# Group-normalised causal pixel attention with residual, softmax sums range-checked

A Trainium2 kernel in Tile, and a series of changes to it. Each change is traced through the code, then its result is given.

`unshifted` runs `B * N + 1` visits, with `N` = 10 (two channel groups, five `VISITS` each). A visit issues `scores` for its own block and `values` for the visit before it. The lists `at`, `beside` and `after` add loads, normalisation, projections, key sums and finishing steps at fixed visits, and `in_turn` interleaves the `beside` chains on the vector engine. The tensor engine fills PSUM, the scalar engine copies most of it out, Pool masks and folds key sums with accumulating DMAs, and the vector engine adds keys, inverts sums and finishes outputs, which SP stores, except the very last part, which goes out on the scalar engine's queue. Under `tc.manual_schedule` the code's order is the issue order; Tile's tracking of tile accesses supplies the waits, and a few explicit semaphores (`bank_free`, `begun`, `arrived`) supply the rest.

## The inputs

The reference program's inputs, by name, type and shape:

~~~text
x: float32 [32, 256, 32, 32]
L0_conv_q_w: float32 [256, 256]
L0_conv_q_b: float32 [256]
L0_conv_kv_w: float32 [512, 256]
L0_conv_kv_b: float32 [512]
~~~

## The kernel

This version passes the check below. Parts that the changes do not touch are left out, as marked.

~~~python
import math
from contextlib import ExitStack
import concourse.bass as bass
import concourse.tile as tile
from concourse import mybir
from concourse.masks import make_identity
from concourse._compat import with_exitstack
F32 = mybir.dt.float32
I32 = mybir.dt.int32
AF = mybir.ActivationFunctionType
ALU = mybir.AluOpType
AX = mybir.AxisListType
ENG = mybir.EngineType
PSUM = bass.MemoryType.PSUM
P = 128
HD = 32
CPG = 8
HALF = 512
MASKED = -10000.0
LOWEST = -1.0e30
SUM_MIN = 1.0e-20
SUM_MAX = 1.0e20
HALFBANK = HALF // 2
SHORT = 3 * P
ROW = 64
KEYS = 64
# ... lines 27 to 36 left out
):
    nc = tc.nc
    B, C, H, W = x.shape
    S = H * W
    NG = C // P
    NB = S // P
    NH = S // HALF
    BPH = HALF // P
    SCALE = 1.0 / math.sqrt(HD)
    const = ctx.enter_context(tc.tile_pool(name="const", bufs=1))
    x_in = x.rearrange("b (g p) h w -> b p g (h w)", p=P)
    x_out = out.rearrange("b (g p) h w -> b p g (h w)", p=P)
    ident = const.tile([P, P], F32, name="ident")
    make_identity(nc, ident)
    ones = const.tile([P, 1], F32, name="ones")
    nc.gpsimd.memset(ones, 1.0)
    power = const.tile([P, NG], F32, name="power")
    nc.gpsimd.memset(power, -0.5)
    pick = const.tile([P, HD], F32, name="pick")
    nc.gpsimd.memset(pick, 1.0)
    avg = const.tile([P, P // CPG, CPG], F32, name="avg")
    nc.gpsimd.memset(avg, 1.0 / CPG)
    nc.gpsimd.affine_select(
        out=avg, in_=avg, pattern=[[-CPG, P // CPG], [0, CPG]],
        compare_op=ALU.is_ge, fill=0.0, base=0, channel_multiplier=1,
    )
    nc.gpsimd.affine_select(
        out=avg, in_=avg, pattern=[[CPG, P // CPG], [0, CPG]],
        compare_op=ALU.is_ge, fill=0.0, base=CPG - 1, channel_multiplier=-1,
    )
    avg = avg.rearrange("p a b -> p (a b)")
    in_range = const.tile([P, ROW], F32, name="in_range")
    nc.gpsimd.memset(in_range, 1.0)
    inv_last = const.tile([P, 4, HALF // HD], F32, name="inv_last")
    place = const.tile([P, 1], mybir.dt.uint32, name="place")
    nc.gpsimd.iota(place, pattern=[[0, 1]], base=0, channel_multiplier=1)
    group_of = const.tile([P, 1], mybir.dt.uint32, name="group_of")
    nc.vector.tensor_scalar(group_of, place, 3, None, ALU.logical_shift_right)
    eps = const.tile([P, 1], F32, name="eps")
    nc.gpsimd.memset(eps, 1e-5)
    wT = const.tile([P, NG, 3 * C], F32, name="wT")
    qk_bias = const.tile([P, 2, NG], F32, name="qk_bias")
    v_bias_col = const.tile([P, NG], F32, name="v_bias_col")
    def unshifted():
        live = {}
        bank_free = [tc.alloc_semaphore(f"bank_free_{k}") for k in range(2)]
        begun = tc.alloc_semaphore("begun")
        xpool = tc.alloc_tile_pool(name="xpool", bufs=4)
        def load_part(b, g, cols):
            if (g, cols.start) == (0, 0):
                live["x", b] = xpool.tile([P, NG, S], F32, tag="x", name=f"x_{b}")
            nc.sync.dma_start(out=live["x", b][:, g, cols], in_=x_in[b, :, g, cols])
        def load(b):
            width = S if b else HALF
            for g in range(NG):
                for at in range(0, S, width):
                    load_part(b, g, slice(at, at + width))
        load(0)
        work = tc.alloc_tile_pool(name="work", bufs=2)
        qkpool = tc.alloc_tile_pool(name="qkpool", bufs=2)
        epool = tc.alloc_tile_pool(name="epool", bufs=3)
        small = tc.alloc_tile_pool(name="small", bufs=2)
        dram = tc.alloc_tile_pool(name="dram", bufs=2, space=bass.MemoryType.DRAM)
        ps_s = tc.alloc_tile_pool(name="ps_s", bufs=2, space=PSUM)
        ps_t = tc.alloc_tile_pool(name="ps_t", bufs=1, space=PSUM)
        ps_o = tc.alloc_tile_pool(name="ps_o", bufs=1, space=PSUM)
        pools = [xpool, work, qkpool, epool, small, dram, ps_s, ps_t, ps_o]
        def lone(name):
            return ps_o.tile([P, HALF], F32, tag="acc", name=name)
        def room(name):
            at = live.pop("room", None)
            if at is None:
                at = ps_s.tile([P, 2, HALF], F32, tag="sT", name=name)
                live["room"] = at
                return at[:, 0, :]
            return at[:, 1, :]
        def load_weights(junk):
            arrived = live["arrived"] = tc.alloc_semaphore("arrived")
            nc.scalar.activation(junk, live["x", 0][:, 0, HALF : HALF + 1], AF.Identity)
            nc.scalar.sem_inc(arrived, 1)
            nc.sync.wait_ge(arrived, 1)
            for n, w in enumerate((q_w, kv_w[0:C], kv_w[C : 2 * C])):
                live["wn", n] = epool.tile([P, 4, SHORT], F32, tag=f"eh{n}", bufs=1, name=f"wn_{n}")[:, :NG, :C]
                nc.sync.dma_start(out=live["wn", n], in_=w.rearrange("(o p) c -> p o c", p=P))
            nc.sync.dma_start(out=qk_bias[:, 0, :], in_=q_b.rearrange("(g p) -> p g", p=P))
            nc.sync.dma_start(out=qk_bias[:, 1, :], in_=kv_b[0:C].rearrange("(g p) -> p g", p=P))
            nc.sync.dma_start(out=v_bias_col, in_=kv_b[C : 2 * C].rearrange("(g p) -> p g", p=P))
        def turn_weights(n):
            wn = live["wn", n]
            pt = ps_s.tile([P, 2, HALF], F32, tag="sT", name=f"wt_{n}")
            for cc in range(NG):
                for o in range(NG):
                    nc.tensor.transpose(pt[:, cc, o * P : (o + 1) * P], wn[:, o, cc * P : (cc + 1) * P], ident)
            nc.scalar.copy(wT[:, :, n * C : (n + 1) * C], pt[:, :, :C])
        def keep_busy(n, width=P):
            pt = ps_s.tile([P, 2, HALF], F32, tag="sT", name="busy")
            for _ in range(n):
                nc.tensor.matmul(pt[:width, 0, :width], lhsT=ident[:, :width], rhs=ident[:, :width], start=True, stop=True)
        def product(out, lhsT, rhs, start=True, stop=True, more=1):
            for c in range(P // HD):
                part, n = slice(HD * c, HD * (c + 1)), more if c == 0 else 1
                width = rhs.shape[-1] // n
                for k in range(n):
                    cols = slice(k * width, (k + 1) * width)
                    nc.tensor.matmul(
                        out[part, cols], lhsT=lhsT[:, part], rhs=rhs[:, cols], start=start, stop=stop, skip_group_check=True
                    )
        def blocks(tokens, s, turned=False):
            of = tokens.rearrange("p (n t) -> p n t", t=P)[:, s::2, :]
            return of[:, :, ::-1] if turned else of
        def norm_channels(b, g):
            if g == 0:
                live["mv", b] = small.tile([P, NG, 2], F32, tag="mv", name=f"mv_{b}")
                live["st", b] = small.tile([P, NG, NH * 6], F32, tag="st", bufs=1, name=f"st_{b}")
            st = live["st", b][:, g, :].rearrange("p (c s) -> p c s", c=NH)
            def one(c):
                nc.vector.bn_stats(st[:, c, :], live["x", b][:, g, c * HALF : (c + 1) * HALF])
            steps = [lambda c=c: one(c) for c in range(NH)]
            if b == 0:
                steps.append(lambda: nc.vector.bn_aggr(live["mv", b][:, g, :], st))
            return steps
        def norm_gather(b):
            n = NH * 6
            each = live["each", b] = dram.tile([P, NG * n], F32, tag="st", name=f"each_{b}")
            nc.sync.dma_start(out=each, in_=live.pop(("st", b)).rearrange("p g s -> p (g s)"))
        def norm_spread(b):
            n = NH * 6
            eight = small.tile([P, HALF], F32, tag="turned", name=f"eight_{b}")[:, : CPG * NG * n]
            live["eight", b] = eight.rearrange("p (c g s) -> p c g s", c=CPG, g=NG)
            nc.gpsimd.indirect_dma_start(
                eight, None, live["each", b].rearrange("(m c) s -> m (c s)", c=CPG),
                bass.IndirectOffsetOnAxis(ap=group_of[:, 0:1], axis=0),
            )
        def norm_groups(b):
            mv = live["mv", b]
            mean = live["minus_mean", b] = small.tile([P, NG], F32, tag="mean", name=f"mean_{b}")
            rstd = live["rstd", b] = small.tile([P, NG], F32, tag="rstd", name=f"rstd_{b}")
            return [lambda g=g: nc.vector.bn_aggr(mv[:, g, :], live["eight", b][:, :, g, :]) for g in range(NG)] + [
                lambda: nc.vector.tensor_scalar(mean, mv[:, :, 0], -1.0, None, ALU.mult),
                lambda: nc.vector.tensor_scalar(rstd, mv[:, :, 1], 1e-5, None, ALU.add),
            ]
        def norm_mean(b):
            mv = live["mv", b]
            pm = lone(f"pm_{b}")
            product(pm[:, :NG], avg, mv[:, :, 0])
            live["dev", b] = small.tile([P, NG], F32, tag="dev", bufs=1, name=f"dev_{b}")
            nc.vector.tensor_sub(live["dev", b], mv[:, :, 0], pm[:, :NG])
            mean = small.tile([P, NG], F32, tag="mean", name=f"mean_{b}")
            nc.scalar.activation(mean, pm[:, :NG], AF.Identity, scale=-1.0)
            live["minus_mean", b] = mean
        def norm_deviation(b):
            mv, dev = live["mv", b], live["dev", b]
            nc.vector.tensor_mul(dev, dev, dev)
            nc.vector.tensor_add(dev, dev, mv[:, :, 1])
        def norm_variance(b):
            pv = lone(f"pv_{b}")
            product(pv[:, :NG], avg, live.pop(("dev", b)))
            rstd = small.tile([P, NG], F32, tag="rstd", name=f"rstd_{b}")
            live["rstd", b] = rstd
            nc.vector.tensor_scalar_add(rstd, pv[:, :NG], 1e-5)
        def norm_rstd(b):
            rstd = live["rstd", b]
            nc.gpsimd.tensor_tensor(rstd, rstd, power, ALU.pow)
            if b == 0:
                return
            live["shift", b] = small.tile([P, NG], F32, tag="shift", name=f"shift_{b}")
            nc.gpsimd.tensor_tensor(live["shift", b], live["minus_mean", b], rstd, ALU.mult)
        def norm_apply(b, hf, g, which=(0, 1)):
            if (g, which[0]) == (0, 0):
                live["xn", b, hf] = work.tile([P, NG, HALF], F32, tag="xn", bufs=2, name=f"xn_{b}_{hf}")
            xn, xt = live["xn", b, hf][:, g, :], live["x", b][:, g, hf * HALF : (hf + 1) * HALF]
            rstd = live["rstd", b][:, g : g + 1]
            for s in which:
# ... lines 210 to 212 left out
                elif b == 0:
                    nc.vector.tensor_scalar(to, of, live["minus_mean", b][:, g : g + 1], rstd, ALU.add, ALU.mult)
                else:
                    nc.scalar.activation(to, of, AF.Identity, bias=live["shift", b][:, g : g + 1], scale=rstd)
        def project_qk(b, g, n, hf, bank=room):
            key = ("qk"[n], b, g)
            if hf == 0:
                live[key] = qkpool.tile([P, S], F32, tag="qk"[n], name=f"{'qk'[n]}_{b}_{g}")
            cols = slice(hf * HALF, (hf + 1) * HALF)
            pp = bank(f"pp_{b}_{g}_{n}_{hf}")
            for cc in range(NG):
                product(
                    pp, wT[:, cc, n * C + g * P : n * C + (g + 1) * P], live["xn", b, hf][:, cc, :],
                    start=cc == 0, stop=cc == NG - 1, more=2 if (g, n, cc) == (0, 0, NG - 1) else 1,
                )
            nc.scalar.activation(
                live[key][:, cols], pp, AF.Identity, bias=qk_bias[:, n, g : g + 1], scale=(SCALE, 1.0)[n],
            )
        def project_v(b, n, bank=room):
            if n == 0:
                live["v", b] = work.tile([P, NB, C], F32, tag="v", name=f"v_{b}")
            pp = bank(f"ppv_{b}_{n}").rearrange("p (s c) -> p s c", c=C)
            hf, at = divmod(2 * n * P, HALF)
            for s in range(2):
                tokens = slice(at + s * P, at + (s + 1) * P)
                for cc in range(NG):
                    product(
                        pp[:, s, :], live["xn", b, hf][:, cc, tokens], wT[:, cc, 2 * C : 3 * C], start=cc == 0, stop=cc == NG - 1,
                    )
            nc.scalar.copy(live["v", b][:, 2 * n : 2 * n + 2, :], pp)
        def projections(b):
            def qk(n, g, hf, *bank):
                return lambda: project_qk(b, g, n, hf, *bank)
            def v(n, *bank):
                return lambda: project_v(b, n, *bank)
            early = [lone] if b == 0 else []
            return [
                qk(0, 0, 0, *early), qk(1, 0, 0), qk(0, 0, 1, *early), v(0, *early), qk(1, 0, 1), qk(0, 1, 0, lone),
                qk(1, 1, 0), v(1), v(2), v(3), qk(0, 1, 1), qk(1, 1, 1, lone),
            ]
        def both(label, kb, first, width, at=0):
            return [(label, c, at, kb, first, width) for c in (0, KEYS)]
        def row(kb, blocks, more=()):
            return [
                ("o", 0, 0, kb + 1, (kb + 1) * P, KEYS), ("o", KEYS, 0, kb + 1, (kb + 1) * P, P),
                ("e", 0, KEYS, kb, kb * P, blocks * P),
                ("e", KEYS, P, kb, kb * P + KEYS, blocks * P - KEYS),
            ] + list(more)
# ... lines 261 to 302 left out
        def score(b, g, to, op):
            j, c, _, at, kb, first, width = op
            rows = slice(HD * j, HD * (j + 1))
            return nc.tensor.matmul(
                to[c : c + KEYS, at : at + width], lhsT=live["k", b, g][rows, kb * P + c : kb * P + c + KEYS],
                rhs=live["q", b, g][rows, first : first + width], start=True, stop=True, skip_group_check=True,
            )
        def select(to, of, odd):
            nc.gpsimd.affine_select(
                out=to, in_=of, pattern=[[0, 4], [(1, -1)[odd], P]], compare_op=ALU.is_gt, fill=0.0, base=0,
                channel_multiplier=(-1, 1)[odd],
            )
        def mask(b, g, i):
            e, eh = live["e", b, g, "L", i], live["e", b, g, "H", i]
            if i == 0:
                select(e[:, :, :P], e[:, :, :P], 0)
                nc.gpsimd.memset(e[0:1, :, 0:1], 1.0)
                select(eh[:, :, :P], eh[:, :, :P], 1)
            elif i < 4:
                square = epool.tile([P, 4, 2 * P], F32, tag="d", bufs=3, name=f"diagonal_{b}_{g}_{i}")
                live["e", b, g, "D", i] = square
                for s in range(2):
                    select(square[:, :, s * P : (s + 1) * P], eh[:, :, (1 - s) * KEYS : (3 - s) * KEYS], s)
        def scores(b, v):
# ... lines 327 to 331 left out
            e = epool.tile([P, 4, HALF], F32, tag="e0" if i < 2 else "e", bufs=4 if i < 2 else 3, name=f"e_{name}")
            eh = epool.tile([P, 4, SHORT], F32, tag=f"eh{(b * N + v) % 3}", bufs=1, name=f"eh_{name}")
            heads = [sooner, [j for j in range(4) if j not in sooner]]
            banks = [ps_s.tile([P, 2, HALF], F32, tag="sT", name=f"sT_{name}_{a}") for a in range(2)]
            tri = ps_t.tile([P, 3 * HALF], F32, tag="tri", name=f"tri_{name}")
# ... lines 337 to 372 left out
        def tile_of(b, g, at):
            kind, i, cols = at
            return live["e", b, g, kind, i][:, :, cols]
        def values(b, v, part):
            g, i = divmod(v, len(VISITS))
            hf, *parts = PRODUCTS[i]
            total = sum(map(len, parts))
            for n, (at, kb, of) in enumerate(parts[part], part * len(parts[0])):
                first, last = FIRST[hf] == i and n == 0, LAST[hf] == i and n == total - 1
                if first:
                    live["acc"] = lone(f"acc_{b}_{g}_{hf}")
                acc, e = live["acc"], tile_of(b, g, at)
                for j in range(4):
                    h = 4 * g + j
                    nc.tensor.matmul(
                        acc[HD * j : HD * (j + 1), of], lhsT=live["v", b][:, kb, h * HD : (h + 1) * HD],
                        rhs=e[:, j, :], start=first, stop=last, skip_group_check=True,
                    )
            if part and LAST[hf] == i:
                if (b, g, hf) == (B - 1, NG - 1, NH - 1):
                    live["num", b, NH * g + hf] = acc
                else:
                    num = work.tile([P, HALF], F32, tag="num", bufs=8, name=f"num_{b}_{g}_{hf}")
                    nc.scalar.copy(num, acc)
                    live["num", b, NH * g + hf] = num
        def add_keys(b, v):
            g, i = divmod(v, len(VISITS))
            def one(to, at):
                to = tile_of(b, g, to)
                nc.vector.tensor_add(to, to, tile_of(b, g, at))
            hf = PRODUCTS[i][0]
            if LAST[hf] == i:
                live["sum", b, g, hf] = live["e", b, g, "L", hf]
            return [lambda pair=pair: one(*pair) for pair in ADDS[i]]
        def in_turn(chains):
            chains = [list(c) for c in chains]
            while any(chains):
                for c in chains:
                    if c:
                        c.pop(0)()
        def fold(b, n, rows):
            total = live["sum", b, *divmod(n, NH)]
            if (n, rows) == (1, HD):
                nc.gpsimd.drain()
            if (n, rows) == (1, 2 * HD):
                nc.gpsimd.wait_ge(begun, b + 1)
            nc.gpsimd.dma_start(out=total[:rows], in_=total[rows : 2 * rows], accum_op=ALU.add)
        def stack(b, n):
            if n == 0:
                live["folded", b] = work.tile([P, 4, HALF], F32, tag="folded", bufs=1, name=f"folded_{b}")
            total = live.pop(("sum", b, *divmod(n, NH)))
            nc.sync.dma_start(out=live["folded", b][n * HD : (n + 1) * HD], in_=total[:HD])
        def sum_folded(b, heads):
            if heads.start == 0:
                live["rows", b] = small.tile([P, ROW], F32, tag="rows", name=f"rows_{b}")
            def turn(j):
                live["turned", j] = small.tile([P, HALF], F32, tag="turned", name=f"turned_{b}_{j}")
                nc.vector.transpose(live["turned", j], live["folded", b][:, j, :])
            def reduce(j):
                nc.vector.tensor_reduce(
                    live["rows", b][:, j * HALF // HD : (j + 1) * HALF // HD],
                    live.pop(("turned", j)).rearrange("p (k r) -> p k r", r=HD), AX.X, ALU.add,
                )
            return [lambda j=j, f=f: f(j) for f in (turn, reduce) for j in heads]
        def sum_keys(pd, e, of, start=True, stop=True):
            for j in range(4):
                nc.tensor.matmul(
                    pd[HD * j : HD * (j + 1), of], lhsT=pick, rhs=e[:, j, :],
                    start=start, stop=stop, skip_group_check=True,
                )
        def sums(n, parts, more=True):
            start = ("pd", n) not in live
            if start:
                live["pd", n] = room(f"pd_{n}")
            for k, (at, of) in enumerate(parts):
                sum_keys(
                    live["pd", n], tile_of(B - 1, n // NH, at), of, start and k == 0, k == len(parts) - 1 and not more
                )
            if n == 3:
                live["den", n] = live["pd", n]
            elif not more:
                live["den", n] = small.tile([P, HALF], F32, tag="den", bufs=2, name=f"den_{n}")
                nc.scalar.copy(live["den", n], live["pd", n])
        def check(rows, least, most):
            nc.vector.scalar_tensor_tensor(in_range, rows, least, in_range, ALU.is_ge, ALU.mult)
            nc.vector.scalar_tensor_tensor(in_range, rows, most, in_range, ALU.is_le, ALU.mult)
        def invert(b, between=lambda: None):
            rows = live["rows", b]
            if b == B - 2:
                check(rows, SUM_MIN, SUM_MAX)
            inv = small.tile([P, ROW], F32, tag="inv", name=f"inv_{b}")
            nc.vector.reciprocal(inv, rows)
            between()
            turned = small.tile([P, ROW], F32, tag="inv_turned", name=f"inv_turned_{b}")
            nc.vector.transpose(turned, inv)
            if "inverses" not in live:
                live["inverses"] = dram.tile([B - 1, 2, 4, 2, HALF], F32, tag="inv", bufs=1, name="inverses")
            spread = live["spread", b] = live["inverses"][b]
            nc.sync.dma_start(
                out=spread.rearrange("a n j (m c) -> (n j m) a c", c=HD), in_=turned.rearrange("p (a c) -> p a c", a=2),
            )
        def gather_inverses():
            n = (B - 2) * ROW
            live["gathered"] = xpool.tile([P, NG, S], F32, tag="x", name="gathered").rearrange("p g s -> p (g s)")[:, :n]
            nc.sync.dma_start(
                out=live["gathered"],
                in_=live["inverses"][: B - 2].rearrange("b a n j q -> (b a n j q)").rearrange("(p c) -> p c", p=P),
            )
        def check_gathered():
            inv = live["gathered"]
            held = xpool.tile([P, NG, S], F32, tag="x", name="held").rearrange("p g s -> p (g s)")[:, : (B - 2) * ROW]
            nc.vector.tensor_scalar(held, inv, 1.0 / SUM_MAX, None, ALU.is_ge)
            nc.vector.scalar_tensor_tensor(held, inv, 1.0 / SUM_MIN, held, ALU.is_le, ALU.mult)
            nc.vector.tensor_reduce(in_range, held.rearrange("p (b k) -> p k b", k=ROW), AX.X, ALU.min)
        def with_scores(ahead=0):
            v = live["visit"]
            more = [n for i in range(v + 1, v + 1 + ahead) for n in PROGRAMS[i % len(VISITS)][1].values()]
            nc.sync.wait_ge(bank_free[0], live["free", 0] + more.count(0))
        def spread_inverses(b, h):
            if h == 0:
                live["rb", b] = work.tile([P, 4, HALF], F32, tag="rb", bufs=1, name=f"rb_{b}")
            nc.sync.dma_start(
                out=live["rb", b][h * HD : (h + 1) * HD],
                in_=live["spread", b][h // 2, :, h % 2, :].unsqueeze(0).broadcast_to([HD, 4, HALF]),
            )
        def invert_here(b, n, within=slice(0, HALF)):
            if ("rb", b) not in live:
                live["rb", b] = work.tile([P, 4, HALF], F32, tag="folded", bufs=1, name="rb_last")
            k = (within.stop - within.start) // HD
            turned = small.tile([P, HALF], F32, tag="turned", name=f"turned_{b}_{n}_{within.start}")[:, : k * HD]
            inv = inv_last[:, n, within.start // HD : within.stop // HD]
            return [
                lambda: nc.vector.transpose(turned, live["den", n][:, within]),
                lambda: nc.vector.reciprocal(inv, turned.rearrange("p (k r) -> p k r", r=HD)[:, :, 0]),
                lambda: nc.vector.transpose(
                    live["rb", b][:, n, within].rearrange("p (k r) -> p k r", r=HD),
                    inv.unsqueeze(2).broadcast_to([P, k, HD]),
                ),
            ]
        def finish(b, n, within=slice(0, HALF), later=None, queue=nc.sync):
            g, hf = divmod(n, NH)
            cols = slice(hf * HALF + within.start, hf * HALF + within.stop)
            num, rb, xt = live["num", b, n], live["rb", b][:, n, within], live["x", b]
            num = num[:, within]
            start, count = within.start // P, (within.stop - within.start) // P
            def add(s):
                nc.vector.scalar_tensor_tensor(
                    blocks(rb, s), blocks(num, s, (start + s) % 2 == 1), v_bias_col[:, g : g + 1],
                    blocks(xt[:, g, cols], s), ALU.add, ALU.add,
                )
            def end():
                if cols.start == 0:
                    nc.vector.tensor_copy(rb[:, 0:1], xt[:, g, 0:1])
                send = lambda: queue.dma_start(out=x_out[b, :, g, cols], in_=rb)
                if later is None:
                    send()
                else:
                    later(send)
            parts = min(count, 2)
            return [lambda: nc.vector.tensor_mul(num, num, rb)] + [lambda s=s: add(s) for s in range(parts - 1)] + [
                lambda: (add(parts - 1), end())
            ]
        def end_last(b):
            both = [slice(0, HALF - P), slice(HALF - P, HALF)]
            in_turn([invert_here(b, 3, part) for part in both])
            last = inv_last.rearrange("p n k -> p (n k)")
            bounds = [small.tile([P, ROW], F32, tag=tag, name=f"{tag}_last") for tag in ("rows", "inv")]
            nc.gpsimd.tensor_scalar(bounds[0], last, 1.0 / SUM_MAX, None, ALU.is_ge)
            nc.gpsimd.tensor_scalar(bounds[1], last, 1.0 / SUM_MIN, None, ALU.is_le)
            pc = room("pc")
            for n, part in enumerate([in_range] + bounds):
                nc.tensor.matmul(pc[0:1, :ROW], lhsT=ones, rhs=part, start=n == 0, stop=n == 2)
            count = const.tile([1, 1], F32, name="count")
            nc.scalar.activation(pc[0:1, :ROW], pc[0:1, :ROW], AF.Identity, accum_out=count)
            inside = const.tile([1, 1], I32, name="inside")
            nc.scalar.copy(inside, count)
            in_turn([finish(b, 3, part, queue=nc.sync if part.start == 0 else nc.scalar) for part in both])
            return inside
        Q = lambda a, b: slice(int(a * P), int(b * P))
        WHOLE = "1s0 2s1 3s2 0L 2L 1L 3L W 0s0 1s1 W 2s2"
        VISITS = [
            (0, 0, both("s", 1, P, 3 * P), (0, 2), WHOLE),
            (0, HALF, row(2, 2), (2, 3), "2e2 1e1 3La 0e0 0o0 3Lb 2L 1L 0L W 3e2 3o2 2e1 W 1o0 2o1 1e0"),
            (
                1, HALF, row(4, 1, both("x", 5, 6 * P, P + KEYS, P + KEYS)), (2, 3),
                "1e1 2x2 0x0 3Lb 0o0 1x1 2Lb 0e0 3La 1Lb 2La W 0Lb 3o2 1La 3x2 W 2o1 0La 2e1 1o0 3e2 1e0 2x1",
            ),
            (
                2, HALF, row(6, 2, both("x", 5, 7 * P + KEYS, KEYS, 2 * P + KEYS)), (0, 1),
                "3x2 1o0 2o1 0Lb 1e0 2e1 3e2 1Lb 3o2 0La 2Lb 1La 3Lb W 0o0 2La 0e0 3La 1e1 0x0 W 2e2 2x2 1x1",
            ),
            (3, HALF, both("s", 4, 5 * P, 3 * P), (0, 2), WHOLE),
        ]
        N = NG * len(VISITS)
        PROGRAMS = [program(i) for i in range(len(VISITS))]
        PRODUCTS = [
# ... lines 569 to 586 left out
        FIRST, LAST = (0, 2), (1, 4)
        ADDS = [
# ... lines 589 to 603 left out
        WHOLE_OF = [(("L", n % NH, Q(0, 4)), Q(0, 4)) for n in range(NG * NH)]
        FIRST_ROWS = [(("H", 0, Q(0, 3)), Q(1, 4)), (("D", 1, Q(0, 2)), Q(2, 4)), (("H", 1, Q(1.5, 2.5)), Q(3, 4))]
        SECOND = [(("L", 2, Q(0, 4)), Q(0, 4)), (("H", 2, Q(1.5, 3)), Q(2, 3.5))]
        THIRD = [
# ... lines 608 to 610 left out
        FOURTH = [(("D", 3, Q(0, 2)), Q(2, 4)), (("L", 4, Q(0, 4)), Q(0, 4)), (("H", 4, Q(0, 3)), Q(1, 4))]
        at, after, beside = {}, {}, {}
        def when(i, f, where=at):
            where.setdefault(i, []).append(f)
        def prepare(b, whens):
            for n, f in zip(whens, [
                lambda: norm_channels(b, 0), lambda: norm_channels(b, 1), lambda: norm_gather(b), lambda: norm_spread(b),
                lambda: norm_groups(b), lambda: norm_rstd(b),
            ] + [lambda hf=hf, g=g: norm_apply(b, hf, g) for hf, g in ((0, 0), (0, 1), (1, 0))]
              + [lambda s=s: norm_apply(b, 1, 1, (s,)) for s in range(2)]):
                if n is None:
                    in_turn([f() or []])
                elif isinstance(n, tuple):
                    n[1].setdefault(n[0], []).insert(len(beside.get(n[0], ())) if n[1] is beside else 0, f)
                else:
                    when(n, f, after)
        def between():
            for chain in live["chains"]:
                if chain:
                    chain.pop(0)()
                    return
        PROJECT = (-5, -4, -2, -3, 0, 1, 1, -1, 2, 4, 3, 6)
        PREPARE = (-13, -12, -10, -10, -9, -8, -7, -6, -4, -4, -3)
        SUMS = (4, 6, 8, 11)
        STACK = (6, 9, 11, 14)
        LOAD = 5
        SPREAD = (1, 1, 3, 4)
        FINISH = (N + 11, N + 11, N + 12, N + 13)
        every = range(4)
        ALIGN = 52, 0, 16
        with tc.manual_schedule(engines={ENG.PE, ENG.Activation, ENG.DVE, ENG.Pool, ENG.SP}):
            junk = small.tile([P, 1], F32, tag="most", name="junk")
# ... lines 643 to 649 left out
            for g in range(NG):
                in_turn([norm_channels(0, g)])
            norm_mean(0)
            keep_busy(6, HD)
            odd = work.tile([P, 4, HALF], F32, tag="folded", bufs=1, name="less_mean")[:, 0, :]
# ... lines 655 to 660 left out
            if B > 1:
                nc.scalar.sem_inc(live["arrived"], 1)
                nc.sync.wait_ge(live["arrived"], 2)
                load(1)
            for _ in range(ALIGN[2]):
                nc.sync.drain()
            norm_deviation(0)
            norm_variance(0)
# ... lines 669 to 686 left out
            for b in range(B):
                first, last = b * N, b == B - 1
                if b >= 1:
                    for n, f in zip(PROJECT, projections(b)):
                        when(first + n, f)
                if b >= 2:
                    for n in range(NG * NH):
                        cols = slice(n % NH * HALF, (n % NH + 1) * HALF)
                        v = max(first - 2 * N + LOAD, 0)
                        if n % NH == 0:
                            when(v, lambda n=n: with_scores(n // NH))
                        when(v, lambda b=b, n=n, cols=cols: load_part(b, n // NH, cols))
                    prepare(b, [
                        (first + n, {5: at}.get(k, beside)) if k in (0, 1, 4, 5) else first + n for k, n in enumerate(PREPARE)
                    ])
                if not last:
                    for n in every:
                        v = first + SUMS[n]
                        when(v, lambda b=b, n=n: fold(b, n, 2 * HD), at if n == 0 else after)
                        when(v + 1, lambda b=b, n=n: fold(b, n, HD), after)
                        when(first + STACK[n], lambda b=b, n=n: stack(b, n), at if n else after)
                    late = b == B - 2
                    v = first + N + (4 if late else 5)
                    when(v, lambda b=b: sum_folded(b, every[:2]), beside)
                    when(v + 1, lambda b=b: sum_folded(b, every[2:]), beside)
                    when(v + 2, lambda b=b: invert(b, between))
                    for n in every:
                        at_visit = v + 2 + (0 if late else SPREAD[n])
                        if not late and n > 1:
                            when(at_visit, with_scores)
                        when(at_visit, lambda b=b, n=n: spread_inverses(b, n))
                    for n in every:
                        v = first + (N + 8 + n // 2 if late else FINISH[n])
                        later = None if late else lambda send, first=first, v=v, n=n: when(*((first + 2 * N + 3, send) if n < 2 else (v + 1, send, after)))
                        when(v, lambda b=b, n=n, later=later: finish(b, n, later=later), beside)
                else:
                    if B > 2:
                        when(first + 4, gather_inverses)
                        when(first + 5, check_gathered, after)
                    when(first + 4, lambda: sums(0, WHOLE_OF[:1], False), after)
                    when(first + 5, lambda: sums(1, WHOLE_OF[1:2] + THIRD + FOURTH, False), after)
                    when(first + 7, lambda: sums(2, WHOLE_OF[2:3] + FIRST_ROWS, False), after)
                    for n, v in enumerate((6, 7, 8)):
                        when(first + v, lambda b=b, n=n: in_turn([invert_here(b, n)]), after)
                        when(first + v, lambda b=b, n=n: in_turn([finish(b, n)]), after)
            for i in range(B * N + 1):
                live["visit"] = i
                live.pop("room", None)
                if i < B * N:
                    scores(*divmod(i, N))
                b, v = divmod(i - 1, N)
                if i == B * N:
                    sums(3, FOURTH, False)
                live["chains"] = [f() for f in beside.pop(i, ())]
                if i:
                    values(b, v, 0)
                for f in at.pop(i, ()):
                    f()
                if i:
                    values(b, v, 1)
                    adds = [add_keys(b, v)] if b < B - 1 or v < 3 else []
                    in_turn(adds + live["chains"])
                if i == B * N - 1:
                    sums(3, WHOLE_OF[3:] + SECOND + THIRD)
                for f in after.pop(i, ()):
                    f()
            assert not at and not after and not beside
            inside = end_last(B - 1)
        for p in reversed(pools):
            p.release()
        for ins in nc.cur_bb.bb.instructions:
            if "TilePoolBoundary op=release" in ins.concise():
                tc.declare_no_dep(ins, group="first", reason="exponentials behind them are waited for")
        return inside
    def shifted():
        with ExitStack() as inner:
            pool = inner.enter_context(tc.tile_pool(name="g_pool", bufs=1))
            ps = inner.enter_context(tc.tile_pool(name="g_ps", bufs=1, space=PSUM))
            v_bias = pool.tile([P, C], F32, name="v_bias")
            nc.sync.dma_start(out=v_bias, in_=kv_b[C : 2 * C].rearrange("(o c) -> o c", o=1).broadcast_to([P, C]))
            masked_bias = pool.tile([P, 1], F32, name="masked_bias")
            nc.gpsimd.memset(masked_bias, MASKED)
            hidden_i = pool.tile([P, NB], I32, name="hidden_i")
            nc.gpsimd.iota(hidden_i, pattern=[[-P, NB]], base=S, channel_multiplier=-1)
            hidden = pool.tile([P, NB], F32, name="hidden")
            nc.gpsimd.tensor_copy(hidden, hidden_i)
            mask = pool.tile([P, 2 * S], F32, name="mask")
# ... lines 774 to 778 left out
            head_rows = pool.tile([P, 4], F32, name="head_rows")
# ... lines 780 to 788 left out
            head_cols = pool.tile([P, 4 * P], F32, name="head_cols")
# ... lines 790 to 792 left out
            with tc.For_i(0, B, 1) as b:
                xt = pool.tile([P, NG, S], F32, name="g_x")
                nc.sync.dma_start(out=xt, in_=x_in[bass.ds(b, 1)].rearrange("o p g s -> p (o g) s"))
                mv = pool.tile([P, NG, 2], F32, name="g_mv")
                for g in range(NG):
                    st = pool.tile([P, NH, 6], F32, name="g_st")
# ... lines 799 to 801 left out
                pp = ps.tile([P, HALF], F32, name="g_pp")
                nc.tensor.matmul(pp[:, :NG], lhsT=avg, rhs=mv[:, :, 0], start=True, stop=True)
                mean = pool.tile([P, NG], F32, name="g_mean")
                nc.scalar.activation(mean, pp[:, :NG], AF.Identity, scale=-1.0)
                dev = pool.tile([P, NG], F32, name="g_dev")
# ... lines 807 to 810 left out
                rstd = pool.tile([P, NG], F32, name="g_rstd")
                nc.scalar.activation(rstd, pp[:, :NG], AF.Identity, bias=eps)
                nc.gpsimd.tensor_tensor(rstd, rstd, power, ALU.pow)
                xn = pool.tile([P, NG, S], F32, name="g_xn")
# ... lines 815 to 818 left out
                v = pool.tile([P, NB * C], F32, name="g_v")
                still = pool.tile([P, NG, P], F32, name="g_still")
# ... lines 821 to 827 left out
                y = pool.tile([P, NG * S], F32, name="g_y")
                nc.gpsimd.tensor_copy(y, xt.rearrange("p g s -> p (g s)"))
                with tc.For_i(0, NG, 1) as g:
                    qk = pool.tile([P, 2 * S], F32, name="g_qk")
# ... lines 832 to 843 left out
                    vg = pool.tile([P, NB, P], F32, name="g_vg")
                    nc.gpsimd.tensor_copy(vg, v.rearrange("p (k c) -> p k c", c=C)[:, :, bass.ds(g * P, P)])
                    with tc.For_i(0, NB, 1) as i, tc.For_i(0, 4, 1) as j:
                        qj = pool.tile([P, P], F32, name="g_qj")
                        nc.scalar.activation(qj, qk[:, bass.ds(i * P, P)], AF.Identity, scale=head_rows[:, bass.ds(j, 1)])
                        sc = ps.tile([P, S], F32, name="g_sc")
# ... lines 850 to 854 left out
                        e = pool.tile([P, S], F32, name="g_e")
                        nc.vector.tensor_add(e, sc, mask[:, bass.ds(S - i * P, S)])
                        shift = pool.tile([P, 1], F32, name="g_shift")
                        nc.vector.tensor_reduce(shift, e, AX.X, ALU.max)
                        nc.vector.tensor_scalar(shift, shift, -1.0, -MASKED, ALU.mult, ALU.min)
                        rest = pool.tile([P, 1], F32, name="g_rest")
                        nc.scalar.activation(rest, shift, AF.Exp, bias=masked_bias)
                        nc.gpsimd.tensor_tensor(rest, rest, hidden[:, bass.ds(i, 1)], ALU.mult)
                        total = pool.tile([P, 1], F32, name="g_total")
# ... lines 864 to 867 left out
                        vj = pool.tile([P, NB, P], F32, name="g_vj")
# ... lines 869 to 871 left out
                        pt = ps.tile([P, S], F32, name="g_pt")
                        for k in range(NB):
                            nc.tensor.transpose(pt[:, k * P : (k + 1) * P], e[:, k * P : (k + 1) * P], ident)
                        eT = pool.tile([P, S], F32, name="g_eT")
                        nc.scalar.copy(eT, pt)
                        acc = ps.tile([P, P], F32, name="g_acc")
# ... lines 878 to 887 left out
    ALL = 3 * P * ROW
# ... lines 889 to 893 left out
_INS = ["x", "L0_conv_q_w", "L0_conv_q_b", "L0_conv_kv_w", "L0_conv_kv_b"]
def kernel(**inputs):
# ... lines 896 to 902 left out
    for name in _INS:
        a = _np.ascontiguousarray(inputs[name])
        arrays[f"in_{name}_dram"] = a
        args.append(nc.dram_tensor(f"in_{name}_dram", a.shape, _mybir.dt.from_np(a.dtype), kind="ExternalInput").ap())
    shape = inputs["x"].shape
    args.append(nc.dram_tensor("out_0_dram", shape, _mybir.dt.float32, kind="ExternalOutput").ap())
# ... lines 909 to 913 left out
~~~

## The check

Each version is built for the chip and then run in the instruction-level simulator with its race detector on. The run must end, and the outputs must be finite and agree with the reference within bounds. A version can fail by a data race (a PSUM bank conflict among them), a semaphore race, a deadlock, NaN or inf, wrong values, a read of memory that it has not written, or a refusal by the build. The simulator fills memory that was never written with NaN and refuses most reads of bytes that still belong to an earlier tile. Tile gives a tile its slot at its first write; tiles of one tag take their slots in the order in which the code first writes them, while other ready work may be reordered; a deadlock over slots is found when the kernel is built.

## Change 1, to the kernel above

This one passes the check and is taken as given; a later change starts from it.

~~~diff
--- before.py
+++ after.py
@@ -81,6 +81,7 @@
         live = {}
         bank_free = [tc.alloc_semaphore(f"bank_free_{k}") for k in range(2)]
         begun = tc.alloc_semaphore("begun")
+        copied = tc.alloc_semaphore("copied")
         xpool = tc.alloc_tile_pool(name="xpool", bufs=4)
         def load_part(b, g, cols):
             if (g, cols.start) == (0, 0):
@@ -228,6 +229,8 @@
             nc.scalar.activation(
                 live[key][:, cols], pp, AF.Identity, bias=qk_bias[:, n, g : g + 1], scale=(SCALE, 1.0)[n],
             )
+            if (g, n, hf) == (1, 1, 0):
+                nc.scalar.sem_inc(copied, 1)
         def project_v(b, n, bank=room):
             if n == 0:
                 live["v", b] = work.tile([P, NB, C], F32, tag="v", name=f"v_{b}")
@@ -416,6 +419,8 @@
                 nc.gpsimd.drain()
             if (n, rows) == (1, 2 * HD):
                 nc.gpsimd.wait_ge(begun, b + 1)
+            if (n, rows) == (3, 2 * HD):
+                nc.gpsimd.wait_ge(copied, b + 2)
             nc.gpsimd.dma_start(out=total[:rows], in_=total[rows : 2 * rows], accum_op=ALU.add)
         def stack(b, n):
             if n == 0:
@@ -453,13 +458,16 @@
             elif not more:
                 live["den", n] = small.tile([P, HALF], F32, tag="den", bufs=2, name=f"den_{n}")
                 nc.scalar.copy(live["den", n], live["pd", n])
-        def check(rows, least, most):
-            nc.vector.scalar_tensor_tensor(in_range, rows, least, in_range, ALU.is_ge, ALU.mult)
-            nc.vector.scalar_tensor_tensor(in_range, rows, most, in_range, ALU.is_le, ALU.mult)
+        def check(b):
+            rows = live["rows", b]
+            def both():
+                nc.vector.scalar_tensor_tensor(in_range, rows, SUM_MIN, in_range, ALU.is_ge, ALU.mult)
+                nc.vector.scalar_tensor_tensor(in_range, rows, SUM_MAX, in_range, ALU.is_le, ALU.mult)
+            return [both]
         def invert(b, between=lambda: None):
             rows = live["rows", b]
             if b == B - 2:
-                check(rows, SUM_MIN, SUM_MAX)
+                in_turn([check(b)])
             inv = small.tile([P, ROW], F32, tag="inv", name=f"inv_{b}")
             nc.vector.reciprocal(inv, rows)
             between()
@@ -471,19 +479,6 @@
             nc.sync.dma_start(
                 out=spread.rearrange("a n j (m c) -> (n j m) a c", c=HD), in_=turned.rearrange("p (a c) -> p a c", a=2),
             )
-        def gather_inverses():
-            n = (B - 2) * ROW
-            live["gathered"] = xpool.tile([P, NG, S], F32, tag="x", name="gathered").rearrange("p g s -> p (g s)")[:, :n]
-            nc.sync.dma_start(
-                out=live["gathered"],
-                in_=live["inverses"][: B - 2].rearrange("b a n j q -> (b a n j q)").rearrange("(p c) -> p c", p=P),
-            )
-        def check_gathered():
-            inv = live["gathered"]
-            held = xpool.tile([P, NG, S], F32, tag="x", name="held").rearrange("p g s -> p (g s)")[:, : (B - 2) * ROW]
-            nc.vector.tensor_scalar(held, inv, 1.0 / SUM_MAX, None, ALU.is_ge)
-            nc.vector.scalar_tensor_tensor(held, inv, 1.0 / SUM_MIN, held, ALU.is_le, ALU.mult)
-            nc.vector.tensor_reduce(in_range, held.rearrange("p (b k) -> p k b", k=ROW), AX.X, ALU.min)
         def with_scores(ahead=0):
             v = live["visit"]
             more = [n for i in range(v + 1, v + 1 + ahead) for n in PROGRAMS[i % len(VISITS)][1].values()]
@@ -715,17 +710,16 @@
                         if not late and n > 1:
                             when(at_visit, with_scores)
                         when(at_visit, lambda b=b, n=n: spread_inverses(b, n))
+                    if not late:
+                        when(first + FINISH[0], lambda b=b: check(b), beside)
                     for n in every:
                         v = first + (N + 8 + n // 2 if late else FINISH[n])
                         later = None if late else lambda send, first=first, v=v, n=n: when(*((first + 2 * N + 3, send) if n < 2 else (v + 1, send, after)))
                         when(v, lambda b=b, n=n, later=later: finish(b, n, later=later), beside)
                 else:
-                    if B > 2:
-                        when(first + 4, gather_inverses)
-                        when(first + 5, check_gathered, after)
                     when(first + 4, lambda: sums(0, WHOLE_OF[:1], False), after)
-                    when(first + 5, lambda: sums(1, WHOLE_OF[1:2] + THIRD + FOURTH, False), after)
-                    when(first + 7, lambda: sums(2, WHOLE_OF[2:3] + FIRST_ROWS, False), after)
+                    when(first + 7, lambda: sums(1, WHOLE_OF[1:2], False))
+                    when(first + 8, lambda: sums(2, WHOLE_OF[2:3] + FIRST_ROWS, False))
                     for n, v in enumerate((6, 7, 8)):
                         when(first + v, lambda b=b, n=n: in_turn([invert_here(b, n)]), after)
                         when(first + v, lambda b=b, n=n: in_turn([finish(b, n)]), after)
@@ -744,7 +738,7 @@
                     f()
                 if i:
                     values(b, v, 1)
-                    adds = [add_keys(b, v)] if b < B - 1 or v < 3 else []
+                    adds = [add_keys(b, v)] if b < B - 1 or v < len(VISITS) else []
                     in_turn(adds + live["chains"])
                 if i == B * N - 1:
                     sums(3, WHOLE_OF[3:] + SECOND + THIRD)
~~~

## Change 2, to the kernel above

~~~diff
--- before.py
+++ after.py
@@ -546,7 +546,8 @@
             nc.scalar.activation(pc[0:1, :ROW], pc[0:1, :ROW], AF.Identity, accum_out=count)
             inside = const.tile([1, 1], I32, name="inside")
             nc.scalar.copy(inside, count)
-            in_turn([finish(b, 3, part, queue=nc.sync if part.start == 0 else nc.scalar) for part in both])
+            for part in both:
+                in_turn([finish(b, 3, part, queue=nc.sync if part.start == 0 else nc.scalar)])
             return inside
         Q = lambda a, b: slice(int(a * P), int(b * P))
         WHOLE = "1s0 2s1 3s2 0L 2L 1L 3L W 0s0 1s1 W 2s2"
@@ -621,7 +622,7 @@
                 if n is None:
                     in_turn([f() or []])
                 elif isinstance(n, tuple):
-                    n[1].setdefault(n[0], []).insert(len(beside.get(n[0], ())) if n[1] is beside else 0, f)
+                    n[1].setdefault(n[0], []).insert(0, f)
                 else:
                     when(n, f, after)
         def between():
@@ -727,7 +728,7 @@
                     when(first + 5, lambda: sums(1, WHOLE_OF[1:2] + THIRD + FOURTH, False), after)
                     when(first + 7, lambda: sums(2, WHOLE_OF[2:3] + FIRST_ROWS, False), after)
                     for n, v in enumerate((6, 7, 8)):
-                        when(first + v, lambda b=b, n=n: in_turn([invert_here(b, n)]), after)
+                        when(first + v, lambda b=b, n=n: invert_here(b, n), after)
                         when(first + v, lambda b=b, n=n: in_turn([finish(b, n)]), after)
             for i in range(B * N + 1):
                 live["visit"] = i
~~~

The change finishes the two last parts one after the other, inserts prepared steps at the front of their lists, and schedules `invert_here` without its `in_turn` wrapper. Two things are to be checked: whether inserting at index 0 keeps the order that the chains in `beside` need, and whether the steps of `invert_here(b, n)` are issued before `finish(b, n)` reads `live["rb", b]`.

`prepare` sends three chains to `beside`: `norm_channels` at visits `first - 13` and `first - 12`, and `norm_groups` at `first - 9`. With `N` = 10 only the last shares a visit with other chains, `finish(b - 3, 0)` and `finish(b - 3, 1)`. Those use `num`, `rb` and `x`; `norm_groups` uses `mv`, `eight`, `mean` and `rstd`. Each chain pops from its own front, so index 0 keeps every needed order.

`invert_here` returns a list of three lambdas, which issue nothing until something such as `in_turn` calls them. The loop `for f in after.pop(i, ()): f()` drops the list. The call still sets `live["rb", b]` to `rb_last`, but neither transpose is issued. The next entry at `first + 6` is `finish(b, 0)`, whose first step `nc.vector.tensor_mul(num, num, rb)` reads `rb_last` with no write before it. Tag `folded` has one slot, whose bytes still belong to the `folded` tile of batch `B - 2`.

`end_last` would also read unwritten columns of `inv_last`, but only after the loop. A chip would multiply by stale sums.

Verdict: it reads memory that it has not written, or goes out of bounds.

Result: the version read memory that it had not written, or went out of bounds.

~~~text
RuntimeError: Attempt to read data for sbuf tensor rb_last_27609 (id: 1704) accessed memory that's potentially conflicting with
  - folded_30_26753 (line 422, id: 1654)
~~~

## Change 3, to the kernel above

~~~diff
--- before.py
+++ after.py
@@ -500,15 +500,13 @@
                 live["rb", b] = work.tile([P, 4, HALF], F32, tag="folded", bufs=1, name="rb_last")
             k = (within.stop - within.start) // HD
             turned = small.tile([P, HALF], F32, tag="turned", name=f"turned_{b}_{n}_{within.start}")[:, : k * HD]
+            nc.vector.transpose(turned, live["den", n][:, within])
             inv = inv_last[:, n, within.start // HD : within.stop // HD]
-            return [
-                lambda: nc.vector.transpose(turned, live["den", n][:, within]),
-                lambda: nc.vector.reciprocal(inv, turned.rearrange("p (k r) -> p k r", r=HD)[:, :, 0]),
-                lambda: nc.vector.transpose(
-                    live["rb", b][:, n, within].rearrange("p (k r) -> p k r", r=HD),
-                    inv.unsqueeze(2).broadcast_to([P, k, HD]),
-                ),
-            ]
+            nc.vector.reciprocal(inv, turned.rearrange("p (k r) -> p k r", r=HD)[:, :, 0])
+            nc.vector.transpose(
+                live["rb", b][:, n, within].rearrange("p (k r) -> p k r", r=HD),
+                inv.unsqueeze(2).broadcast_to([P, k, HD]),
+            )
         def finish(b, n, within=slice(0, HALF), later=None, queue=nc.sync):
             g, hf = divmod(n, NH)
             cols = slice(hf * HALF + within.start, hf * HALF + within.stop)
@@ -534,7 +532,8 @@
             ]
         def end_last(b):
             both = [slice(0, HALF - P), slice(HALF - P, HALF)]
-            in_turn([invert_here(b, 3, part) for part in both])
+            for part in both:
+                invert_here(b, 3, part)
             last = inv_last.rearrange("p n k -> p (n k)")
             bounds = [small.tile([P, ROW], F32, tag=tag, name=f"{tag}_last") for tag in ("rows", "inv")]
             nc.gpsimd.tensor_scalar(bounds[0], last, 1.0 / SUM_MAX, None, ALU.is_ge)
@@ -546,7 +545,8 @@
             nc.scalar.activation(pc[0:1, :ROW], pc[0:1, :ROW], AF.Identity, accum_out=count)
             inside = const.tile([1, 1], I32, name="inside")
             nc.scalar.copy(inside, count)
-            in_turn([finish(b, 3, part, queue=nc.sync if part.start == 0 else nc.scalar) for part in both])
+            for part in both:
+                in_turn([finish(b, 3, part, queue=nc.sync if part.start == 0 else nc.scalar)])
             return inside
         Q = lambda a, b: slice(int(a * P), int(b * P))
         WHOLE = "1s0 2s1 3s2 0L 2L 1L 3L W 0s0 1s1 W 2s2"
@@ -621,7 +621,7 @@
                 if n is None:
                     in_turn([f() or []])
                 elif isinstance(n, tuple):
-                    n[1].setdefault(n[0], []).insert(len(beside.get(n[0], ())) if n[1] is beside else 0, f)
+                    n[1].setdefault(n[0], []).insert(0, f)
                 else:
                     when(n, f, after)
         def between():
@@ -727,7 +727,7 @@
                     when(first + 5, lambda: sums(1, WHOLE_OF[1:2] + THIRD + FOURTH, False), after)
                     when(first + 7, lambda: sums(2, WHOLE_OF[2:3] + FIRST_ROWS, False), after)
                     for n, v in enumerate((6, 7, 8)):
-                        when(first + v, lambda b=b, n=n: in_turn([invert_here(b, n)]), after)
+                        when(first + v, lambda b=b, n=n: invert_here(b, n), after)
                         when(first + v, lambda b=b, n=n: in_turn([finish(b, n)]), after)
             for i in range(B * N + 1):
                 live["visit"] = i
~~~

The change makes `invert_here` issue its three vector instructions itself, calls it without `in_turn`, runs the last parts one after the other, and inserts prepared steps at the front of their lists. Two things are to be checked: whether every call of `invert_here` writes its columns of `rb` before `finish` reads them, and whether inserting at index 0 keeps the order that the chains in `beside` need.

For `v` = 6, 7, 8 the entry for `invert_here(b, n)` is put into `after` just before the one for `finish(b, n)`. Called there, it now issues transpose, reciprocal and transpose itself, the last writing `rb[:, n, 0:512]` on all 128 partitions, which is what `finish` multiplies by. Its `den` comes from `sums` at `first + 4`, `+ 5` and `+ 7`, each earlier. `end_last` calls it for 384 and 128 columns, together the 512 of `n` = 3, before its own `finish` chains. `rb_last` takes the single `folded` slot at `first + 6`; `sum_folded(B - 2, ...)` last reads that slot at `first + 5`.

`prepare` gives `beside` two `norm_channels` chains and `norm_groups`. Only `norm_groups(b)`, at `first - 9`, meets others: `finish(b - 3, 0)` and `finish(b - 3, 1)`. It touches `mv`, `eight`, `mean` and `rstd`, they touch `num`, `rb` and `x`, and `in_turn` pops each chain from its front. Position among the chains therefore orders no shared data.

The two last parts hold separate columns, so running them in sequence changes no operand.

Verdict: it passes the check.

Result: the version passed the check.

## Change 4, on top of change 1

~~~diff
--- before.py
+++ after.py
@@ -473,9 +473,7 @@
             between()
             turned = small.tile([P, ROW], F32, tag="inv_turned", name=f"inv_turned_{b}")
             nc.vector.transpose(turned, inv)
-            if "inverses" not in live:
-                live["inverses"] = dram.tile([B - 1, 2, 4, 2, HALF], F32, tag="inv", bufs=1, name="inverses")
-            spread = live["spread", b] = live["inverses"][b]
+            spread = live["spread", b] = dram.tile([2, 4, 2, HALF], F32, tag="inv", name=f"inverses_{b}")
             nc.sync.dma_start(
                 out=spread.rearrange("a n j (m c) -> (n j m) a c", c=HD), in_=turned.rearrange("p (a c) -> p a c", a=2),
             )
~~~

The change replaces the single DRAM tile `inverses`, indexed by batch, with one tile per batch under tag `inv`. Two things are to be checked: whether all `spread_inverses(b, h)` reads of a batch's tile are issued after `invert(b)` writes it, and whether no remaining code that runs reads `live["inverses"]`.

Pool `dram` has `bufs=2`, and each batch now has a tile of its own. For batches before `B - 2`, `invert(b)` writes the tile at `first + 17`, and `spread_inverses(b, h)` reads it at `first + 18`, `18`, `20` and `21` by `SPREAD`; for `B - 2` all stand in `at` of `first + 16`, with `invert` first. All four reads are issued after that write. The DMA page of the Trainium skill states that one queue does not order two DMAs, so issue alone is not enough; Tile's tracking of tile accesses makes the reads wait for that write, and those waits point only backwards.

`live["inverses"]` was named only in the three lines removed from `invert`; `spread_inverses` reads `live["spread", b]`, still set there. The tile is `[2, 4, 2, HALF]`, 8192 elements, the shape that indexing by batch gave. Its view `(n j m) a c` has 128 rows of 2 by 32, matching `turned`, and `[h // 2, :, h % 2, :]` still selects 4 by 512.

Verdict: it passes the check.

Result: the version passed the check.

## Change 5, on top of change 4

~~~diff
--- before.py
+++ after.py
@@ -229,8 +229,6 @@
             nc.scalar.activation(
                 live[key][:, cols], pp, AF.Identity, bias=qk_bias[:, n, g : g + 1], scale=(SCALE, 1.0)[n],
             )
-            if (g, n, hf) == (1, 1, 0):
-                nc.scalar.sem_inc(copied, 1)
         def project_v(b, n, bank=room):
             if n == 0:
                 live["v", b] = work.tile([P, NB, C], F32, tag="v", name=f"v_{b}")
@@ -419,8 +417,6 @@
                 nc.gpsimd.drain()
             if (n, rows) == (1, 2 * HD):
                 nc.gpsimd.wait_ge(begun, b + 1)
-            if (n, rows) == (3, 2 * HD):
-                nc.gpsimd.wait_ge(copied, b + 2)
             nc.gpsimd.dma_start(out=total[:rows], in_=total[rows : 2 * rows], accum_op=ALU.add)
         def stack(b, n):
             if n == 0:
@@ -477,6 +473,19 @@
             nc.sync.dma_start(
                 out=spread.rearrange("a n j (m c) -> (n j m) a c", c=HD), in_=turned.rearrange("p (a c) -> p a c", a=2),
             )
+        def gather_inverses():
+            n = (B - 2) * ROW
+            live["gathered"] = xpool.tile([P, NG, S], F32, tag="x", name="gathered").rearrange("p g s -> p (g s)")[:, :n]
+            nc.sync.dma_start(
+                out=live["gathered"],
+                in_=live["inverses"][: B - 2].rearrange("b a n j q -> (b a n j q)").rearrange("(p c) -> p c", p=P),
+            )
+        def check_gathered():
+            inv = live["gathered"]
+            held = xpool.tile([P, NG, S], F32, tag="x", name="held").rearrange("p g s -> p (g s)")[:, : (B - 2) * ROW]
+            nc.vector.tensor_scalar(held, inv, 1.0 / SUM_MAX, None, ALU.is_ge)
+            nc.vector.scalar_tensor_tensor(held, inv, 1.0 / SUM_MIN, held, ALU.is_le, ALU.mult)
+            nc.vector.tensor_reduce(in_range, held.rearrange("p (b k) -> p k b", k=ROW), AX.X, ALU.min)
         def with_scores(ahead=0):
             v = live["visit"]
             more = [n for i in range(v + 1, v + 1 + ahead) for n in PROGRAMS[i % len(VISITS)][1].values()]
@@ -539,7 +548,8 @@
             nc.scalar.activation(pc[0:1, :ROW], pc[0:1, :ROW], AF.Identity, accum_out=count)
             inside = const.tile([1, 1], I32, name="inside")
             nc.scalar.copy(inside, count)
-            in_turn([finish(b, 3, part, queue=nc.sync if part.start == 0 else nc.scalar) for part in both])
+            for part in both:
+                in_turn([finish(b, 3, part, queue=nc.sync if part.start == 0 else nc.scalar)])
             return inside
         Q = lambda a, b: slice(int(a * P), int(b * P))
         WHOLE = "1s0 2s1 3s2 0L 2L 1L 3L W 0s0 1s1 W 2s2"
@@ -614,7 +624,7 @@
                 if n is None:
                     in_turn([f() or []])
                 elif isinstance(n, tuple):
-                    n[1].setdefault(n[0], []).insert(len(beside.get(n[0], ())) if n[1] is beside else 0, f)
+                    n[1].setdefault(n[0], []).insert(0, f)
                 else:
                     when(n, f, after)
         def between():
@@ -708,8 +718,6 @@
                         if not late and n > 1:
                             when(at_visit, with_scores)
                         when(at_visit, lambda b=b, n=n: spread_inverses(b, n))
-                    if not late:
-                        when(first + FINISH[0], lambda b=b: check(b), beside)
                     for n in every:
                         v = first + (N + 8 + n // 2 if late else FINISH[n])
                         later = None if late else lambda send, first=first, v=v, n=n: when(*((first + 2 * N + 3, send) if n < 2 else (v + 1, send, after)))
~~~

The change removes the `copied` increment and wait, drops the scheduled `check(b)`, defines `gather_inverses` and `check_gathered`, serialises the last finishes, and inserts prepared steps at list fronts. Two things are to be checked: whether `fold(b, 3, 2 * HD)` is ordered correctly without waiting on `copied`, and whether everything the check requires of `in_range` holds with the range tests that are still issued.

`fold(b, 3, 2 * HD)` works on `live["sum", b, 1, 1]`, the `L` tile that `add_keys(b, 9)` names at visit `first + 10`. The batch's last adds are traced in that visit, and the fold stands in `after` of `first + 11`, so Tile makes Pool's DMA wait for them. The `copied` increment followed a write to the key tile of batch `b + 1`, which the fold does not touch. Increment and wait go together, so no wait is left unfed.

`in_range` is filled with 1.0 by a memset over all 128 by 64 elements. Each test multiplies it by 0 or 1, and `invert` still issues both tests for `B - 2`. No output step reads it; apart from the tests themselves only the count does, and with `bounds` it reaches 3 × 128 × 64 = 24576, which is `ALL`. A sum between `SUM_MIN` and `SUM_MAX` gave factor 1.0, so dropping its test leaves `in_range` equal. What goes is the guard on batches before `B - 2`.

`gather_inverses` and `check_gathered` are never scheduled. `norm_groups`, moved ahead of `finish`, shares no tile with it.

Verdict: it passes the check.

Result: the version passed the check.

## Change 6, on top of change 3

~~~diff
--- before.py
+++ after.py
@@ -635,7 +635,7 @@
         STACK = (6, 9, 11, 14)
         LOAD = 5
         SPREAD = (1, 1, 3, 4)
-        FINISH = (N + 11, N + 11, N + 12, N + 13)
+        FINISH = (N + 10, N + 11, N + 12, N + 13)
         every = range(4)
         ALIGN = 52, 0, 16
         with tc.manual_schedule(engines={ENG.PE, ENG.Activation, ENG.DVE, ENG.Pool, ENG.SP}):
~~~

The change moves the first entry of `FINISH` from `N + 11` to `N + 10`, so `finish(b, 0)` joins the `beside` chains one visit earlier for batches before `B - 2`. Two things are to be checked: whether the deferred `send` still lands at a visit after the last write of its columns, and whether all four `spread_inverses(b, h)` writes to `rb` are issued before `finish(b, 0)` reads it.

`finish(b, 0)` hands its store to `later`, and for `n < 2` that registers `send` in `at` of `first + 2 * N + 3`, visit `first + 23`. Its last vector write is now issued in visit `first + 20`, three visits before, and visit 23 has not been popped when `send` is registered. The store still follows the chain.

The spreads stand at `first + N + 5 + 2 + SPREAD[n]`: visits `first + 18`, `18`, `20` and `21` for `h` = 0 to 3. Each fills 32 partitions of `rb`, so `h` = 3 owns partitions 96 to 127. Within a visit the `at` entries come before `in_turn(adds + live["chains"])`, so `h` = 2 is in time at `first + 20`, but `h` = 3 is traced one visit later.

For `b` = 0 the chain at visit 20 starts with `nc.vector.tensor_mul(num, num, rb)` over all 128 partitions. `rb_0` is the first tile of tag `rb`, and its partitions 96 to 127 have had no write. A chip would be harmed as well: the late spread also overwrites the finished values there.

Verdict: it reads memory that it has not written, or goes out of bounds.

Result: the version read memory that it had not written, or went out of bounds.

~~~text
RuntimeError: Attempt to read data for sbuf tensor rb_0_1940 (id: 132) accessed memory that's partially uninitialized
~~~
